# A change to a kernel

A Trainium2 kernel in Tile. Each change is traced through the code before it is run; then its result is given, and at the end why.

## The inputs

From the reference program:

~~~python
kernel_name = 'mk_prb_d1_jaxref_r4_92c536'
~~~

The reference program's inputs, by name, type and shape:

~~~text
L0_attn_x: float32 [4, 1024, 256]
L0_attn_W_qkv: float32 [256, 768]
L0_attn_b_qkv: float32 [768]
L0_attn_W_out: float32 [256, 256]
L0_attn_b_out: float32 [256]
L0_ffn_w_gate: float32 [16, 256]
L0_ffn_w1_e: float32 [16, 128, 256]
L0_ffn_w3_e: float32 [16, 128, 256]
L0_ffn_w2_e: float32 [16, 256, 128]
L0_ffn_w1_s: float32 [256, 256]
L0_ffn_w3_s: float32 [256, 256]
L0_ffn_w2_s: float32 [256, 256]
~~~

## The kernel

This version passes the check below. Parts that the changes do not touch are left out, as marked.

~~~python
from contextlib import ExitStack
import concourse.bass as bass
import concourse.tile as tile
from concourse import mybir
from concourse.masks import make_identity
from concourse._compat import with_exitstack
F32 = mybir.dt.float32
I32 = mybir.dt.int32
AF = mybir.ActivationFunctionType
ALU = mybir.AluOpType
AX = mybir.AxisListType
PSUM = bass.MemoryType.PSUM
P = 128
B, T, C = 4, 1024, 256
H, DH = 16, 16
NC_ = C // P
TT = T // P
NT = B * TT
NG = H // 4
E, F = 16, 128
FS = 256
G, EG = 4, 4
TOPK_G, TOPK = 2, 4
VS = DH + 1
VW = H * VS + 16
HALF = 512
QT = 4
SL = 256
R = SL // P
PAIRS = (NT * P * TOPK // P + E - 1 + R - 1) // R
TILES = PAIRS * R
SLOTS = TILES * P
WE = 2 * NC_ * F + C
STEPS = B * NG * 2 * TT
PROJECT = 29
ROUTE_FROM = 9
PUT_FROM = 33
TILES_FROM = 98
SHARED = ((10, 36),)
GET_AHEAD = 3
FILL_FROM, FILLS = 9, 8
FFN_AHEAD = 3
@with_exitstack
def kernel_body(
    ctx: ExitStack,
    tc: tile.TileContext,
    x: bass.AP,
    w_qkv: bass.AP,
    b_qkv: bass.AP,
    w_out: bass.AP,
    b_out: bass.AP,
    w_gate: bass.AP,
    w1: bass.AP,
    w3: bass.AP,
    w2: bass.AP,
    w1s: bass.AP,
    w3s: bass.AP,
    w2s: bass.AP,
    cos: bass.AP,
    sin: bass.AP,
    out: bass.AP,
):
    nc = tc.nc
    xf = x.rearrange("b t c -> (b t) c")
    outf = out.rearrange("b t c -> (b t) c")
    keep = ctx.enter_context(tc.tile_pool(name="keep", bufs=1))
    dram = ctx.enter_context(tc.tile_pool(name="dram", bufs=1, space=bass.MemoryType.DRAM))
    banks = ctx.enter_context(tc.tile_pool(name="banks", bufs=8, space=PSUM))
    k = Kit(tc, banks)
    k.ident = keep.tile([P, P], F32, name="ident")
    make_identity(nc, k.ident)
    power = keep.tile([P, QT], F32, name="power")
    nc.gpsimd.memset(power, -0.5)
    k.slot_i = keep.tile([P, NT, TOPK], I32, name="slot_i")
    k.wk = keep.tile([P, NT, TOPK], F32, name="wk")
    k.tile_e = keep.tile([P, TILES], I32, name="tile_e")
    wqkv_sb = keep.tile([P, NC_, 3 * C + E], F32, name="wqkv_sb")
    bqk_sb = keep.tile([P, 2 * C], F32, name="bqk_sb")
    bv_sb = keep.tile([P, NC_], F32, name="bv_sb")
    wout_sb = keep.tile([P, NC_, C], F32, name="wout_sb")
    cos_sb = keep.tile([P, TT, DH], F32, name="cos_sb")
    sin_sb = keep.tile([P, TT, DH], F32, name="sin_sb")
    k.bo_sb = keep.tile([P, C], F32, name="bo_sb")
    k.w1s_sb = keep.tile([P, NC_, FS], F32, name="w1s_sb")
    k.w3s_sb = keep.tile([P, NC_, FS], F32, name="w3s_sb")
    k.w2s_sb = keep.tile([P, FS // P, C], F32, name="w2s_sb")
    k.xnd = dram.tile([NT * P, C], F32, name="xnd")
    k.xnTd = dram.tile([B, P, NC_, T], F32, name="xnTd")
    k.xs = dram.tile([SLOTS, C], F32, name="xs")
    k.ys = dram.tile([SLOTS, C], F32, name="ys")
    k.we = dram.tile([E * P, WE], F32, name="we")
    k.acc = dram.tile([NT * P, C], F32, name="acc")
    k.xf, k.outf = xf, outf
    att = Attention(ctx, k, wqkv_sb, bqk_sb, bv_sb, wout_sb, cos_sb, sin_sb)
    k.xnTp = ctx.enter_context(tc.tile_pool(name="xnTp", bufs=2))
    xnT = {}
    rt = tc.tile_pool(name="rt", bufs=1, side="right")
    rt_pool = rt.__enter__()
    logits = rt_pool.tile([P, NT, E], F32, name="logits", tag="logits")
    ff = ctx.enter_context(tc.tile_pool(name="ff", bufs=2))
    norm = Norm(k, att, ff, keep, logits, power)
    att.logits = logits
    wg_sb = wqkv_sb[:, :, 3 * C :]
    nc.scalar.dma_start(out=wg_sb, in_=w_gate.rearrange("(c p) e -> p c e", p=P))
    wg8 = keep.tile([P, NC_, P // E, E], F32, name="wg8")
    nc.scalar.copy(wg8, wg_sb.unsqueeze(2).to_broadcast([P, NC_, P // E, E]))
    norm.wg8 = wg8.rearrange("p c r e -> p c (r e)")
    nc.scalar.dma_start(out=k.bo_sb, in_=b_out.partition_broadcast(P))
    nc.scalar.dma_start(out=bv_sb, in_=b_qkv[2 * C :].rearrange("(c p) -> p c", p=P))
    norm.load(0)
    norm.load(1)
    k.sp(wqkv_sb[:, :, : 3 * C], w_qkv.rearrange("(c p) f -> p c f", p=P))
    k.sp(bqk_sb, b_qkv[: 2 * C].partition_broadcast(P))
    k.sp(cos_sb, cos.rearrange("(t p) d -> p t d", p=P))
    k.sp(sin_sb, sin.rearrange("(t p) d -> p t d", p=P))
    for q in range(2, NT // QT):
        norm.load(q)
    att.xnT = xnT = norm.xnT
    norm.first(0)
    norm.first(1)
    norm.turn(0, 0)
    norm.turn(0, 1)
    stats, powers = norm.stats_later()
    for t in range(TT + 2):
        if t in (2, 3):
            norm.turn(1, t - 2)
        if t == 3:
            norm.store(0)
            norm.store(1)
        if t < TT:
            att.product(0, t)
        if t >= 6:
            att.max_round(0, 0, 2 * (t - 6))
        if t >= 2:
            att.turn_unit(0, t - 2)
            for _ in range(7):
                if stats:
                    stats.pop(0)()
        if t < TT:
            att.rotate(0, t)
    assert not stats
    with tc.issue_after(k.rotary):
        for power_of in powers:
            power_of()
    norm.scale(2)
    for qt in range(4):
        att.max_round(0, 0, 2 * qt + 1)
    att.max_off(0, 0, 0)
    def weights():
        nc.scalar.dma_start(out=k.w1s_sb, in_=w1s.rearrange("(c p) f -> p c f", p=P))
        nc.scalar.dma_start(out=k.w3s_sb, in_=w3s.rearrange("(c p) f -> p c f", p=P))
        nc.scalar.dma_start(out=k.w2s_sb, in_=w2s.rearrange("(c p) h -> p c h", p=P))
        k.sp(wout_sb, w_out.rearrange("(c p) f -> p c f", p=P))
    def fill(n):
        if n == 0:
            k.zero = ff.tile([P, QT, C], F32, name="zero", tag="st")
            nc.gpsimd.memset(k.zero, 0.0)
        i0, i1 = n * PAIRS // FILLS, (n + 1) * PAIRS // FILLS
        ins = nc.scalar.dma_start(
            out=k.xs[i0 * SL : i1 * SL, :].rearrange("(i p r) c -> p i (r c)", p=P, r=R),
            in_=k.zero[:, :R, :].rearrange("p r c -> p (r c)").unsqueeze(1).to_broadcast(
                [P, i1 - i0, R * C]
            ),
        )
        tc.keep_in_program_order(ins)
    k.at_step = {1: weights}
    for n in range(FILLS):
        k.at_step[FILL_FROM + 2 * n] = lambda n=n: fill(n)
    of_e = k.we.rearrange("(e p) f -> p e f", p=P)
    def line_up(n):
        if n < 2 * NC_:
            i, c = divmod(n, NC_)
            w = (w1, w3)[i][c * P : (c + 1) * P, :].rearrange("p (e f) -> p e f", f=F)
            to = of_e[:, :, n * F : (n + 1) * F]
        else:
            w = w2.rearrange("p (e f) -> p e f", f=C)
            to = of_e[:, :, 2 * NC_ * F :]
        nc.scalar.dma_start(out=to, in_=w)
    for n in range(5):
        k.at_step[FILL_FROM + 2 * FILLS + 3 * n] = lambda n=n: line_up(n)
    beside = Beside(k, xnT, ff)
    routing_tensor = []
    routing = route(k, rt_pool, logits, routing_tensor)
    shared = beside.shared_units()
    n_put = NT * TOPK
    done = {"shared": 0}
    tiles, ex = None, None
    def pieces(step):
        nonlocal tiles
        now = norm.pieces(step, att.own(step))
        while routing_tensor:
            now.append(routing_tensor.pop(0))
        due = 0
        if SHARED[0][0] <= step:
            due = min(SHARED[0][1], 1 + (step - SHARED[0][0]) * 3 // 7)
        if tiles is not None and not tiles:
            due = min(len(shared), SHARED[0][1] + (step - TILES_FROM - PAIRS) * 2 // 5)
        while done["shared"] < due:
            now.append(shared[done["shared"]])
            done["shared"] += 1
        if step == TILES_FROM:
            tiles = beside.expert_units(ex.enter_context(ex_pool()))
        if tiles:
            now.append(tiles.pop(0))
            if not tiles:
                done["tiles"] = step
        return now
    def ex_pool():
        return tc.tile_pool(name="ex", bufs=2, side="right")
    def advance():
        nonlocal routing
        if routing is not None and next(routing, "end") == "end":
            routing = None
            rt.__exit__(None, None, None)
    ex = ExitStack()
    now = pieces(0)
    for step in range(STEPS):
        beside.tick()
        norm.moves(step)
        if step in k.at_step:
            with tc.issue_after(k.last_exp):
                k.at_step[step]()
        bits = []
        if routing is not None and step >= ROUTE_FROM:
            bits += [advance] * (1 if step >= PUT_FROM else 2 if k.ranking else 3)
        if step >= PUT_FROM and beside.put_next < n_put:
            assert k.slots_known
            bits[:0] = [beside.put] * 2
        if step > done.get("tiles", STEPS):
            if beside.got == 0:
                ex.close()
                beside.rows = att.rows = ctx.enter_context(
                    tc.tile_pool(name="gp", bufs=4, side="right")
                )
            for _ in range(2 if step < STEPS - 2 * TT else 1):
                bits += [beside.get, beside.add]
        then = pieces(step + 1) if step + 1 < STEPS else []
        att.step(now, bool(then), bits)
        now = then
    beside.flush()
    att.last_steps()
class Kit:
    def __init__(self, tc, banks):
        self.tc, self.nc, self.banks = tc, tc.nc, banks
        self.last_sp = self.last_exp = None
        self.ranking = self.slots_known = False
        self.summed = 0
    def pe(self, ins):
        self.tc.keep_in_program_order(ins)
    def bank(self, shape, name):
        return self.banks.tile(shape, F32, name=name, tag="b")
    def sp(self, out, in_):
        ins = self.nc.sync.dma_start(out=out, in_=in_)
        self.tc.keep_in_program_order(ins)
        self.last_sp = ins.ins
    def paced(self, ins):
        self.tc.add_manual_dep(
            ins,
            self.pace.name,
            mybir.DependencyInfo(mybir.DependencyClass.Sync, mybir.DependencyReason.DATA),
            reason="pace",
        )
    def rows(self, dram, t, n):
        return dram[t * P : (t + n) * P, :].rearrange("(t p) c -> p t c", p=P)
class Norm:
    def __init__(self, k, att, ff, keep, logits, power):
        self.k, self.nc, self.att, self.ff = k, k.nc, att, ff
        self.logits, self.power = logits, power
        self.less = keep.tile([P, NT], F32, name="less")
        self.sq = keep.tile([P, NT], F32, name="sq")
        self.x4, self.xnT, self.part, self.lg = {}, {}, {}, {}
        self.mv, self.rstd, self.off = {}, {}, {}
    def load(self, q):
        k, att = self.k, self.att
        if q < 2:
            self.x4[q] = att.one.tile([P, QT, C], F32, name=f"x4_{q}", tag=("oc", "acc")[q])
        elif q < 6:
            of = att.qT if q < 4 else att.kT
            if q % 2 == 0:
                of[1, 0] = att.three.tile(
                    [P, 2, T], F32, name=f"qkT_{q}", tag="qT" if q < 4 else "kT"
                )
            self.x4[q] = of[1, 0][:, q % 2, :].rearrange("p (i c) -> p i c", i=QT)
        else:
            self.x4[q] = self.ff.tile([P, QT, C], F32, name=f"x4_{q}", tag="st")
        k.sp(self.x4[q], k.rows(k.xf, q * QT, QT))
    def stats(self, q):
        nc, ff = self.nc, self.ff
        mv = self.mv[q] = ff.tile([P, QT, 2], F32, name=f"mv_{q}", tag="mv")
        for i in range(QT):
            st = ff.tile([P, nc.vector.BN_STATS_DIM], F32, name=f"st_{q}_{i}", tag="bn", bufs=4)
            nc.vector.bn_stats(out=st, in_=self.x4[q][:, i, :])
            nc.vector.bn_aggr(out=mv[:, i, :], in_=st)
        rstd = self.rstd[q] = ff.tile([P, QT], F32, name=f"rstd_{q}", tag="rstd", bufs=8)
        keep = self.k.tc.keep_in_program_order
        keep(nc.gpsimd.tensor_scalar_add(mv[:, :, 1], mv[:, :, 1], 1e-5))
        keep(nc.gpsimd.tensor_tensor(rstd, mv[:, :, 1], self.power, ALU.pow))
    def stats_later(self):
        nc, ff = self.nc, self.ff
        other = [
            self.att.pes.tile([P, HALF], F32, name=f"other_{i}", tag="es")[:, j * C : (j + 1) * C]
            for i in range(2)
            for j in range(2)
        ]
        out, powers = [], []
        def total(q, i):
            n = q * QT + i
            nc.scalar.activation(
                other[n % 2], self.x4[q][:, i, :], AF.Identity, accum_out=self.less[:, n : n + 1]
            )
        def square(q, i):
            n = q * QT + i
            nc.scalar.activation(
                other[2 + n % 2], self.x4[q][:, i, :], AF.Square,
                bias=self.less[:, n : n + 1], accum_out=self.sq[:, n : n + 1],
            )
        def mean(q):
            less = self.less[:, q * QT : (q + 1) * QT]
            nc.gpsimd.tensor_scalar_mul(less, less, -1.0 / C)
        keep = self.k.tc.keep_in_program_order
        def power(q):
            at = slice(q * QT, (q + 1) * QT)
            sq = self.sq[:, at]
            keep(nc.gpsimd.tensor_scalar(sq, sq, 1.0 / C, 1e-5, ALU.mult, ALU.add))
            rstd = self.rstd[q] = ff.tile([P, QT], F32, name=f"rstd_{q}", tag="rstd", bufs=8)
            keep(nc.gpsimd.tensor_tensor(rstd, sq, self.power, ALU.pow))
            off = self.off[q] = ff.tile([P, QT], F32, name=f"off_{q}", tag="off", bufs=6)
            keep(nc.gpsimd.tensor_tensor(off, self.less[:, at], rstd, ALU.mult))
        last = NT // QT
        for q in range(2, last + 1):
            if q < last:
                out += [lambda q=q, i=i: total(q, i) for i in range(QT)] + [lambda q=q: mean(q)]
            if q > 2:
                out += [lambda q=q, i=i: square(q - 1, i) for i in range(QT)]
                powers.append(lambda q=q: power(q - 1))
        return out, powers
    def first(self, q):
        nc = self.nc
        self.stats(q)
        for i in range(QT):
            x = self.x4[q][:, i, :]
            nc.vector.tensor_scalar(
                x, x, self.mv[q][:, i, 0:1], self.rstd[q][:, i : i + 1], ALU.subtract, ALU.mult
            )
    def scale(self, q):
        nc = self.nc
        for i in range(QT):
            x = self.x4[q][:, i, :]
            nc.scalar.activation(
                x, x, AF.Identity,
                bias=self.off[q][:, i : i + 1], scale=self.rstd[q][:, i : i + 1],
            )
    def store(self, q):
        k = self.k
        k.sp(k.rows(k.xnd, q * QT, QT), self.x4[q])
    def turn(self, q, pair):
        nc, k = self.nc, self.k
        b, hf = divmod(q, 2)
        if hf == 0 and pair == 0 and b < 2:
            self.xnT[b] = k.xnTp.tile([P, NC_, T], F32, name=f"xnT_{b}", tag="xnT")
        if pair == 0:
            if b < 2:
                self.part[q] = self.xnT[b][:, :, hf * HALF : (hf + 1) * HALF]
            else:
                self.part[q] = self.att.one.tile(
                    [P, NC_, HALF], F32, name=f"xnTq_{q}", tag=("oc", "acc")[hf]
                )
        pt = k.bank([P, NC_, 2, P], f"pt_{q}_{pair}")
        for i in range(2):
            for c in range(NC_):
                k.pe(
                    nc.tensor.transpose(
                        pt[:, c, i, :], self.x4[q][:, 2 * pair + i, c * P : (c + 1) * P], k.ident
                    )
                )
        nc.scalar.copy(
            self.part[q][:, :, pair * 2 * P : (pair + 1) * 2 * P],
            pt.rearrange("p c i n -> p c (i n)"),
        )
    def gate(self, q):
# ... lines 381 to 389 left out
        lg = self.ff.tile([P, R, C], F32, name=f"lg_{q}", tag="y", bufs=3)
        self.lg[q] = lg.rearrange("p r c -> p (r c)")
        nc.scalar.copy(self.lg[q], ps)
    def logits_of(self, q):
        nc, k = self.nc, self.k
        ps = k.bank([P, QT, P], f"plg_{q}")
        for i in range(QT):
            k.pe(nc.tensor.transpose(ps[:, i, :], self.lg[q][:, i * P : (i + 1) * P], k.ident))
        nc.vector.tensor_copy(self.logits[:, q * QT : (q + 1) * QT, :], ps[:, :, :E])
    def moves(self, step):
        k = self.k
        q = step + 3
        if q < NT // QT:
            with k.tc.issue_after(k.last_exp or k.pace):
                self.scale(q)
        if step + 2 < NT // QT:
            self.store(step + 2)
        if 4 <= step + 1 < NT // QT:
            b, hf = divmod(step + 1, 2)
            k.sp(k.xnTd[b][:, :, hf * HALF : (hf + 1) * HALF], self.part[step + 1])
    def pieces(self, step, own):
        out = []
        if step + 2 < NT // QT:
            out += [lambda: self.turn(step + 2, 0), lambda: self.turn(step + 2, 1)]
        if 2 <= step < NT // QT:
            out.append(lambda: self.logits_of(step))
        if own:
            out.append(own.pop(0))
        if 2 <= step + 1 < NT // QT:
            out.append(lambda: self.gate(step + 1))
        return out + own
def route(k, one, logits, tensor):
    nc = k.nc
# ... lines 423 to 425 left out
    def tile_(shape, name, tag=None, bufs=None):
        return one.tile(shape, F32, name=name, tag=tag or name, bufs=bufs)
    with k.tc.issue_after(k.rotary):
        before = tile_([P, P], "before")
# ... lines 430 to 436 left out
        step_i = one.tile([P, ns], I32, name="step_i")
# ... lines 438 to 440 left out
        tile_i = one.tile([P, TILES], I32, name="tile_i")
# ... lines 442 to 468 left out
    yield
    nc.vector.tensor_tensor(lo, s4[:, :, :, 0], s4[:, :, :, 1], ALU.min)
    yield
    best = tile_([P, 3, n], "best", tag="msk")
    gs, g2, g3 = best[:, 0, :], best[:, 1, :], best[:, 2, :]
    nc.vector.tensor_tensor(gs, hi[:, :, 0], hi[:, :, 1], ALU.max)
    nc.vector.tensor_tensor(g2, hi[:, :, 0], hi[:, :, 1], ALU.min)
    yield
    nc.vector.tensor_tensor(g3, lo[:, :, 0], lo[:, :, 1], ALU.max)
# ... lines 478 to 480 left out
    def rank(dst, vals, m, tag, eng):
        for d in range(1, m):
            ge = tile_([P, NT, m - d], f"ge_{tag}_{d}", tag="ge", bufs=2)
            nc.vector.tensor_tensor(ge, vals[:, :, : m - d], vals[:, :, d:], ALU.is_ge)
            eng.tensor_tensor(dst[:, :, d:], dst[:, :, d:], ge, ALU.add)
            eng.tensor_tensor(dst[:, :, : m - d], dst[:, :, : m - d], ge, ALU.subtract)
            yield
# ... lines 488 to 494 left out
    def each(a):
        return a.rearrange("p t g -> p (t g)").unsqueeze(2).to_broadcast([P, n, EG])
    m3 = msk.rearrange("p t (g e) -> p (t g) e", g=G)
    s3 = sc.rearrange("p t (g e) -> p (t g) e", g=G)
# ... lines 499 to 508 left out
    sel = tile_([P, NT, E], "sel", tag="msk")
    nc.vector.tensor_single_scalar(sel, rk, float(TOPK), op=ALU.is_lt)
    yield
    flat = sel.rearrange("p t e -> p (t e)")
# ... lines 513 to 515 left out
    def by_tile():
        ps = k.bank([P, nb, P], "per_ps")
        for b in range(nb):
            k.pe(
                nc.tensor.matmul(
                    ps[:, b, :], lhsT=flat[:, b * P : (b + 1) * P], rhs=ones, start=True, stop=True
                )
            )
        nc.scalar.copy(per, ps)
        tensor.append(add_up)
# ... lines 526 to 554 left out
    tensor.append(by_tile)
    while not ahead:
        yield
    yield
# ... lines 559 to 591 left out
    def take(vals, dst):
        for i in range(TOPK):
            of = tile_([P, NT, E], f"of_{i}", tag="ge", bufs=2)
            nc.vector.scalar_tensor_tensor(of, rk, float(i), vals, ALU.is_equal, ALU.mult)
            yield
            nc.vector.tensor_reduce(out=dst[:, :, i], in_=of, axis=AX.X, op=ALU.add)
            yield
    slot_k = tile_([P, NT, TOPK], "slot_k", tag="allow")
    yield from take(slot, slot_k)
    nc.vector.tensor_copy(k.slot_i, slot_k)
    k.slots_known = True
    yield
    ended = [tile_([P, TILES], f"ended_{i}") for i in range(2)]
    nc.gpsimd.memset(ended[0], 0.0)
    for e in range(E):
        nc.vector.scalar_tensor_tensor(
            ended[(e + 1) % 2], tile_f, end[:, e : e + 1], ended[e % 2], ALU.is_ge, ALU.add
        )
        yield
    nc.vector.tensor_single_scalar(tile_f, ended[E % 2], float(E - 1), op=ALU.min)
    nc.vector.tensor_copy(k.tile_e, tile_f)
    yield
    wk = k.wk
    yield from take(sc, wk)
    wsum = tile_([P, NT], "wsum")
    nc.vector.tensor_reduce(out=wsum, in_=wk, axis=AX.X, op=ALU.add)
    nc.vector.tensor_scalar_add(wsum, wsum, 1e-6)
    yield
    nc.vector.reciprocal(wsum, wsum)
    yield
    nc.vector.tensor_tensor(wk, wk, wsum.unsqueeze(2).to_broadcast([P, NT, TOPK]), ALU.mult)
class Beside:
    def __init__(self, k, xnT, ff):
        self.k, self.nc, self.tc, self.xnT, self.ff = k, k.nc, k.tc, xnT, ff
        self.rows4, self.held, self.later = {}, [], []
        self.got = self.put_next = 0
        self.back = {1}
        self.yg = self.sum = None
    def tick(self):
        due, self.later = self.later, []
        for f in due:
            f()
    def flush(self):
        while self.later or self.held:
            if self.held:
                self.add()
            self.tick()
    def hidden(self, xT, ws, tag):
        nc, k = self.nc, self.k
        ph = k.bank([P, 2, SL], f"ph_{tag}")
        share = SL // len(ws)
        for n in range(2):
            for r, w in enumerate(ws):
                at = slice(r * share, (r + 1) * share)
                for c in range(NC_):
                    k.pe(
                        nc.tensor.matmul(
                            ph[:, n, at], lhsT=w[n][:, c, :], rhs=xT[:, c, at],
                            start=(c == 0), stop=(c == NC_ - 1),
                        )
                    )
        th = self.ff.tile([P, SL], F32, name=f"th_{tag}", tag="th")
        nc.scalar.activation(th, ph[:, 0, :], AF.Tanh, scale=0.5)
        nc.vector.scalar_tensor_tensor(th, th, 1.0, ph[:, 0, :], ALU.add, ALU.mult)
        gu = self.ff.tile([P, SL], F32, name=f"gu_{tag}", tag="gu", bufs=3)
        nc.vector.tensor_tensor(gu, th, ph[:, 1, :], ALU.mult)
        return gu
    def shared_units(self):
        units = []
        for blk in range(NT * P // SL):
            units += self.shared_block(blk)
        return units
    def shared_block(self, blk):
        k, nc = self.k, self.nc
        b, at = divmod(blk * SL, T)
        st = {"gu": []}
        def first(c):
            def run():
                if c == 0:
                    st["x"] = self.ff.tile([P, R, C], F32, name=f"xb_{blk}", tag="y", bufs=3)
                    k.sp(st["x"], k.rows(k.xf, blk * R, R))
                    nc.gpsimd.tensor_tensor(
                        st["x"], st["x"], k.bo_sb.unsqueeze(1).to_broadcast([P, R, C]), ALU.add
                    )
                if at == 0 and c == 0:
                    self.want(b)
                fs = slice(c * P, (c + 1) * P)
                st["gu"].append(
                    self.hidden(
                        self.xnT[b][:, :, at : at + SL],
                        [(k.w1s_sb[:, :, fs], k.w3s_sb[:, :, fs])], f"s{blk}_{c}",
                    )
                )
            return run
        def last():
            po = k.bank([P, R, C], f"pso_{blk}")
            for r in range(R):
                for c in range(FS // P):
                    k.pe(
                        nc.tensor.matmul(
                            po[:, r, :],
                            lhsT=st["gu"][c][:, r * P : (r + 1) * P],
                            rhs=k.w2s_sb[:, c, :],
                            start=(c == 0), stop=(c == FS // P - 1),
                        )
                    )
            nc.vector.scalar_tensor_tensor(st["x"], po, 0.5, st["x"], ALU.mult, ALU.add)
            self.later.append(lambda: k.sp(k.rows(k.acc, blk * R, R), st["x"]))
        return [first(0), first(1), last]
    def want(self, b):
        for n in range(1, B):
            if n not in self.back and n <= b + 1:
                self.reload(n)
    def reload(self, b):
        k = self.k
        self.back.add(b)
        self.xnT[b] = k.xnTp.tile([P, NC_, T], F32, name=f"xnTb_{b}", tag="xnT")
        k.sp(self.xnT[b], k.xnTd[b])
    def fetch(self, q):
        k = self.k
        self.rows4[q] = self.ff.tile([P, QT, C], F32, name=f"rows_{q}", tag="st")
        k.sp(self.rows4[q], k.rows(k.xnd, q * QT, QT))
    def put(self):
        k, nc, tc = self.k, self.nc, self.tc
        i = self.put_next
        self.put_next += 1
        t, kk = divmod(i, TOPK)
        q = t // QT
        if i == 0:
            self.fetch(0)
            self.fetch(1)
        elif i % (QT * TOPK) == 0 and q + 1 < NT // QT:
            self.fetch(q + 1)
        put = nc.gpsimd.indirect_dma_start(
            out=k.xs,
            out_offset=bass.IndirectOffsetOnAxis(ap=k.slot_i[:, t, kk : kk + 1], axis=0),
            in_=self.rows4[q][:, t % QT, :],
            in_offset=None,
        )
        k.paced(put.ins)
        tc.add_to_no_dep_group("put", put.ins)
        tc.declare_no_dep(put.ins, group="put", reason="rows of their own")
    def expert_units(self, ex):
        k, nc, tc = self.k, self.nc, self.tc
        got, xTs, gus = {}, {}, {}
        def load(i):
            with tc.issue_after(k.last_sp):
                xg = ex.tile([P, R, C], F32, name=f"xg_{i}", tag="xg")
                nc.sync.dma_start(
                    out=xg, in_=k.xs[i * SL : (i + 1) * SL, :].rearrange("(r p) c -> p r c", r=R)
                )
                w = ex.tile([P, R, WE], F32, name=f"w_{i}", tag="w", bufs=3)
                for r in range(R):
                    n = i * R + r
                    e = nc.sync.value_load(k.tile_e[0:1, n : n + 1], min_val=0, max_val=E - 1)
                    last = nc.sync.dma_start(out=w[:, r, :], in_=k.we[bass.ds(e * P, P), :])
            k.last_sp = last.ins
            got[i] = (xg, w)
        def turn(i):
            xg = got[i][0]
            pt = k.bank([P, NC_, R, P], f"ext_{i}")
            for c in range(NC_):
                for r in range(R):
                    k.pe(nc.tensor.transpose(pt[:, c, r, :], xg[:, r, c * P : (c + 1) * P], k.ident))
            xT = self.ff.tile([P, QT, C], F32, name=f"xT_{i}", tag="st")
            xTs[i] = xT[:, :NC_, :]
            nc.scalar.copy(xTs[i], pt.rearrange("p c r n -> p c (r n)"))
        def outer(i):
            py = k.bank([P, R, C], f"exy_{i}")
            for r in range(R):
                k.pe(
                    nc.tensor.matmul(
                        py[:, r, :], lhsT=gus[i][:, r * P : (r + 1) * P],
                        rhs=got[i][1][:, r, 2 * NC_ * F :], start=True, stop=True,
                    )
                )
            y = self.ff.tile([P, R, C], F32, name=f"y_{i}", tag="y", bufs=3)
            nc.scalar.activation(y, py, AF.Copy, scale=0.5)
            self.later.append(
                lambda: k.sp(
                    k.ys[i * SL : (i + 1) * SL, :].rearrange("(r p) c -> p r c", r=R), y
                )
            )
        def gate_and_up(i):
            gu = 2 * NC_ * F
            return [
                got[i][1][:, r, :gu].rearrange("p (n c f) -> n p c f", n=2, c=NC_) for r in range(R)
            ]
        def pair_of(i):
            def run():
                if i == 0:
                    for n in range(FFN_AHEAD - 1):
                        load(n)
                    turn(0)
                if i:
                    outer(i - 1)
                if i + FFN_AHEAD - 1 < PAIRS:
                    load(i + FFN_AHEAD - 1)
                if i + 1 < PAIRS:
                    turn(i + 1)
                gus[i] = self.hidden(xTs[i], gate_and_up(i), f"r{i}")
            return run
        return [pair_of(i) for i in range(PAIRS)] + [lambda: outer(PAIRS - 1)]
    def get(self):
        k, nc, tc = self.k, self.nc, self.tc
        if self.got == NT * TOPK:
            return
        t, kk = divmod(self.got, TOPK)
        self.got += 1
        if kk == 0:
            self.yg = self.rows.tile([P, TOPK, C], F32, name=f"yg_{t}", tag="yg", bufs=3)
            self.sum = self.rows.tile([P, 1, C], F32, name=f"sum_{t}", tag="sum")
            k.sp(self.sum, k.rows(k.acc, t, 1))
        get = nc.gpsimd.indirect_dma_start(
            out=self.yg[:, kk, :],
            out_offset=None,
            in_=k.ys,
            in_offset=bass.IndirectOffsetOnAxis(ap=k.slot_i[:, t, kk : kk + 1], axis=0),
        )
        k.paced(get.ins)
        self.held.append((t, kk, self.yg, self.sum))
    def add(self):
        k, nc = self.k, self.nc
        if len(self.held) <= GET_AHEAD and self.got < NT * TOPK:
            return
        if not self.held:
            return
        t, kk, yg, sm = self.held.pop(0)
        nc.vector.scalar_tensor_tensor(
            sm[:, 0, :], yg[:, kk, :], k.wk[:, t, kk : kk + 1], sm[:, 0, :], ALU.mult, ALU.add
        )
        if kk == TOPK - 1:
            to = k.acc if t >= NT - TT else k.outf
            def store():
                k.sp(k.rows(to, t, 1), sm)
                k.summed = t + 1
            self.later.append(store)
class Attention:
    def __init__(self, ctx, k, wqkv_sb, bqk_sb, bv_sb, wout_sb, cos_sb, sin_sb):
        tc = k.tc
        nc = self.nc = k.nc
        self.k = k
        self.wqkv_sb, self.bqk_sb, self.bv_sb, self.wout_sb = wqkv_sb, bqk_sb, bv_sb, wout_sb
        self.cos_sb, self.sin_sb = cos_sb, sin_sb
        one = self.one = ctx.enter_context(tc.tile_pool(name="at1", bufs=1))
        self.two = ctx.enter_context(tc.tile_pool(name="at2", bufs=2))
        self.three = ctx.enter_context(tc.tile_pool(name="at3", bufs=3))
        self.pes = ctx.enter_context(tc.tile_pool(name="at_e", bufs=10))
        self.pads = []
        for i in range(2):
            pad = one.tile([P, 2 * H, 32], F32, name=f"pad_{i}")
            nc.gpsimd.memset(pad, 0.0)
            nc.gpsimd.memset(pad[:, H:, DH : DH + 1], 1.0)
            self.pads.append(pad)
        self.mxs = []
        for i in range(3):
            mx = one.tile([P, 4, 4, 32], F32, name=f"mx_{i}")
            nc.gpsimd.memset(mx, 0.0)
            self.mxs.append(
                (mx[:, :, :, DH : DH + 1], one.tile([P, 4, 4, 1], F32, name=f"mx2_{i}"), mx)
            )
        self.mx_at = 0
        self.qT, self.kT, self.vv, self.q2, self.mx_of, self.o_tok = {}, {}, {}, {}, {}, {}
        self.av, self.accs, self.stores = {}, {}, []
        self.groups = [(b, g) for b in range(B) for g in range(NG)]
        self.at = 0
        self.late, self.then = [], []
    def project_unit(self, b, t):
        self.product(b, t)
        self.rotate(b, t)
    def product(self, b, t):
        nc, k = self.nc, self.k
        if t == 0:
            for gp in range(2):
                if (b, gp) in self.qT:
                    continue
                self.qT[b, gp] = self.three.tile([P, 2, T], F32, name=f"qT_{b}_{gp}", tag="qT")
                self.kT[b, gp] = self.three.tile([P, 2, T], F32, name=f"kT_{b}_{gp}", tag="kT")
            self.vv[b] = self.two.tile([P, TT, VW], F32, name=f"vv_{b}", tag="vv")
            ones = self.vv[b][:, :, : H * VS].rearrange("p t (h d) -> p t h d", d=VS)
            nc.gpsimd.memset(ones[:, :, :, DH:], 1.0)
            nc.gpsimd.memset(self.vv[b][:, :, H * VS :], 1.0)
        n0 = t * P
        ps = [k.bank([P, HALF], f"pqk_{b}_{t}"), k.bank([P, C + E], f"pv_{b}_{t}")]
        for half, w in ((0, HALF), (1, C if b else C + E)):
            for c in range(NC_):
                k.pe(
                    nc.tensor.matmul(
                        ps[half][:, :w],
                        lhsT=self.xnT[b][:, c, n0 : n0 + P],
                        rhs=self.wqkv_sb[:, c, half * HALF : half * HALF + w],
                        start=(c == 0),
                        stop=(c == NC_ - 1),
                    )
                )
        if b == 0:
            qk, rot = [
                self.pes.tile([P, HALF], F32, name=f"{n}_{b}_{t}", tag="es").rearrange(
                    "p (h d) -> p h d", d=DH
                )
                for n in ("qk", "rot")
            ]
        else:
            qk, rot = [
                self.two.tile([P, 2 * H, DH], F32, name=f"{n}_{b}_{t}", tag=n, bufs=1)
                for n in ("qk", "rot")
            ]
        nc.vector.tensor_tensor(qk.rearrange("p h d -> p (h d)"), ps[0], self.bqk_sb, ALU.add)
        nc.scalar.copy(
            self.vv[b][:, t, : H * VS].rearrange("p (h d) -> p h d", d=VS)[:, :, :DH],
            ps[1][:, :C].rearrange("p (h d) -> p h d", d=DH),
        )
        if b == 0:
            nc.scalar.copy(self.logits[:, t, :], ps[1][:, C:])
        self.qk = qk, rot
    def rotate(self, b, t):
        nc, (qk, rot) = self.nc, self.qk
        hd = DH // 2
        eng = nc.vector if b == 0 and t % 2 == 0 else nc.gpsimd
        pad = self.pads[t % 2]
        for d0, s0 in ((0, hd), (hd, 0)):
            eng.tensor_tensor(
                rot[:, :, d0 : d0 + hd],
                qk[:, :, s0 : s0 + hd],
                self.sin_sb[:, t, d0 : d0 + hd].unsqueeze(1).to_broadcast([P, 2 * H, hd]),
# ... lines 917 to 922 left out
    def fold(self):
        nc, k = self.nc, self.k
        ps = k.bank([P, C], "pbv")
        same = self.two.tile([P, NC_, P], F32, name="bv_same", tag="rot", bufs=1)
# ... lines 927 to 973 left out
    def max_off(self, b, g, qh):
# ... lines 975 to 984 left out
        self.q2[b, g, qh] = self.three.tile([P, HALF], F32, name=f"q2_{b}_{g}_{qh}", tag="q2")
# ... lines 986 to 991 left out
    def exp_one(self, b, g, s, j):
# ... lines 993 to 1005 left out
        e = self.pes.tile([P, HALF], F32, name=f"es_{b}_{g}_{s}_{j}", tag="es")
        k.last_exp = nc.scalar.activation(e, ps, AF.Exp, scale=DH**-0.5).ins
        return e
    def av_part(self, half):
        nc, k = self.nc, self.k
        b, g, s, es, part = self.late[0]
        qh, kc = divmod(s, TT)
        if kc == 0 and part == 0:
            self.av[b, g, qh] = k.bank([P, HALF], f"av_{b}_{g}_{qh}")
        av = self.av[b, g, qh]
        cols = slice(0, HALF) if half == 2 else slice(half * SL, (half + 1) * SL)
        for j in range(4):
            h = 4 * g + j
            k.pe(
                nc.tensor.matmul(
# ... lines 1021 to 1023 left out
                    start=(kc == 0),
                    stop=(kc == TT - 1 and half > 0),
                )
            )
        self.late[0][4] += 1 + half // 2
        if self.late[0][4] < 2:
            return
        self.late.pop(0)
        if kc == TT - 1:
            oT = self.one.tile([P, HALF], F32, name=f"oT_{b}_{g}_{qh}", tag="oT")
            nc.scalar.copy(oT, av)
            self.then.append(lambda: self.normalise(b, g, qh, oT))
    def normalise(self, b, g, qh, oT):
        nc, k = self.nc, self.k
        if (b, qh) not in self.o_tok:
            self.o_tok[b, qh] = self.one.tile([P, 4, C], F32, name=f"ot_{b}_{qh}", tag=f"ot{qh}")
# ... lines 1040 to 1046 left out
        rd = self.two.tile([P, 4, 4], F32, name=f"rd_{b}_{g}_{qh}", tag="rd")
# ... lines 1048 to 1054 left out
    def fetch_acc(self, b, qh):
        k = self.k
        t1 = b * TT + qh * 4 + 4
        assert b + 1 < B or k.summed >= t1
        if b + 1 < B or qh == 0:
            self.accs[b, qh] = self.one.tile([P, 4, C], F32, name=f"acc_{b}_{qh}", tag="acc")
        else:
            self.accs[b, qh] = self.rows.tile([P, 4, C], F32, name=f"acc_{b}_{qh}", bufs=1)
        k.sp(self.accs[b, qh], k.rows(k.acc, b * TT + qh * 4, 4))
    def finish(self, b, qh):
        nc, k = self.nc, self.k
        oc = self.one.tile([P, NC_, 4, P], F32, name=f"oc_{b}_{qh}", tag="oc")
        def turn():
            for c in range(NC_):
                pt = k.bank([P, 4, P], f"pf_{b}_{qh}_{c}")
                for i in range(4):
                    k.pe(
                        nc.tensor.transpose(
                            pt[:, i, :], self.o_tok[b, qh][:, i, c * P : (c + 1) * P], k.ident
                        )
                    )
                nc.scalar.copy(oc[:, c], pt)
        def product():
            acc = self.accs[b, qh]
            for pr in range(2):
# ... lines 1080 to 1092 left out
                nc.vector.tensor_tensor(part, part, py, ALU.add)
            to = k.outf if b == B - 1 else k.acc
            self.stores.append(lambda: k.sp(k.rows(to, b * TT + qh * 4, 4), acc))
        return turn, product
    def max_round(self, b, g, s):
        for j in range(4):
            self.max_one(b, g, s, j)
    def projects(self, at):
        b, r = divmod(at + B * NG * 2 * TT - PROJECT, NG * 2 * TT)
        b -= B - 1
        return (b, r // 2) if b < B and b > 0 and r < 2 * TT and r % 2 == 0 else None
    def own(self, at):
        n, s = divmod(at, 2 * TT)
        b, g = self.groups[n]
        out = []
        if n == 0 and s < 7:
            for r in (s,) if s < 6 else (6, 7):
                out.append(lambda r=r: self.max_round(b, g, TT + r))
        if at == 9:
            out.append(self.fold)
        if s == (7 if n == 0 else 2):
            out.append(lambda: self.max_off(b, g, 1))
        if s == 10 and n + 1 < len(self.groups):
            out.append(lambda: self.max_off(*self.groups[n + 1], 0))
        if s % 8 == 3 and at > 3:
            out.append(lambda: self.then.pop(0)())
        if self.projects(at):
            out.append(lambda: self.project_unit(*self.projects(at)))
        if self.projects(at - 3):
            out.append(lambda: self.turn_unit(*self.projects(at - 3)))
        if g == 0 and b > 0 and s == 5:
            self.parts = self.finish(b - 1, 1)
            out.append(self.parts[0])
        last = 13 if b + 1 < B else 14
        if g == NG - 1 and s == last:
            self.parts = self.finish(b, 0)
            out.append(self.parts[0])
        if g == 0 and b > 0 and s == 6 or g == NG - 1 and s == last + 1:
            out.append(self.parts[1])
        return out
    def step(self, units, more, bits):
        k = self.k
        n, s = divmod(self.at, 2 * TT)
        self.at += 1
        b, g = self.groups[n]
        nxt = self.groups[n + 1] if n + 1 < len(self.groups) else None
        while self.stores:
            self.stores.pop(0)()
        bits, n_bits, hooks = list(bits), len(bits), 0
        def hook(ins):
            nonlocal hooks
            k.pace = ins
            hooks += 1
            with k.tc.issue_after(ins):
                while bits and 4 * (n_bits - len(bits)) < n_bits * hooks:
                    bits.pop(0)()
        def between():
            for unit in units:
                unit()
            if self.late and self.late[0][4]:
                self.av_part(1)
        es = [None] * 4
        for first in range(2):
            for j in range(4):
# ... lines 1157 to 1160 left out
                elif j % 2 == first:
                    es[j] = self.exp_one(b, g, s, j)
                else:
                    self.max_one(*nxt, s, j)
                    hook(k.pace)
            if first == 0:
                between()
        if self.late:
            whole = more or nxt is None or self.late[0][2] % TT == 0
            self.av_part(2 if whole else 0)
        self.late.append([b, g, s, es, 0])
        if g == NG - 1:
            if s == (7 if b + 1 < B else 12):
                self.fetch_acc(b, 0)
            if s == 15 and b + 1 < B:
                self.fetch_acc(b, 1)
    def last_steps(self):
        b = B - 1
        self.fetch_acc(b, 1)
        while self.late:
            self.av_part(1 if self.late[0][4] else 2)
        while self.stores:
            self.stores.pop(0)()
        while self.then:
            self.then.pop(0)()
        for turn_or_product in self.finish(b, 1):
            turn_or_product()
        while self.stores:
            self.stores.pop(0)()
def _rope_tables():
    import numpy as np
    d = np.arange(0, DH, 2, dtype=np.float32) / np.float32(DH)
    inv = (np.float32(1.0) / np.power(np.float32(10000.0), d)).astype(np.float32)
    f = np.arange(T, dtype=np.float32)[:, None] * inv[None, :]
    c, s = np.cos(f), np.sin(f)
    return (
        np.concatenate([c, c], axis=1).astype(np.float32),
        np.concatenate([-s, s], axis=1).astype(np.float32),
    )
def kernel(**inputs):
# ... lines 1201 to 1203 left out
    def a(name):
        return np.asarray(inputs["L0_" + name])
    cos, sin = _rope_tables()
    given = {
# ... lines 1208 to 1224 left out
    for name, v in given.items():
        v = np.ascontiguousarray(v)
        arrays[f"in_{name}_dram"] = v
        args.append(
            nc.dram_tensor(
# ... lines 1230 to 1232 left out
    args.append(nc.dram_tensor("out_0_dram", (B, T, C), F32, kind="ExternalOutput").ap())
    with tile.TileContext(nc) as tc:
        kernel_body(tc, *args)
    r = run_bass_kernel_spmd(nc, [arrays], core_ids=[0])
    return r.results[0]["out_0_dram"]
~~~

## The check

Each version is built for the chip and then run in the instruction-level simulator with its race detector on. The run must end, and the outputs must be finite and agree with the reference within bounds. A version can fail by a data race, a semaphore race, a deadlock, NaN or inf, wrong values, a read of memory that it has not written, or a refusal by the build. The simulator fills memory that was never written with NaN and refuses most reads of bytes that still belong to an earlier tile. Tile gives a tile its slot at its first write; tiles of one tag take their slots in the order in which the code first writes them, while other ready work may be reordered; a deadlock over slots is found when the kernel is built.

## Change 1, to the kernel above

~~~diff
--- before.py
+++ after.py
@@ -35,8 +35,9 @@
 PROJECT = 29
 ROUTE_FROM = 9
 PUT_FROM = 33
-TILES_FROM = 98
-SHARED = ((10, 36),)
+PUT_MORE = 46
+TILES_FROM, TILE_STEPS = 81, 98
+SHARED_FROM, SHARED_FIRST = 10, 28
 GET_AHEAD = 3
 FILL_FROM, FILLS = 9, 8
 FFN_AHEAD = 3
@@ -183,7 +184,7 @@
     routing = route(k, rt_pool, logits, routing_tensor)
     shared = beside.shared_units()
     n_put = NT * TOPK
-    done = {"shared": 0}
+    done = {"shared": 0, "halves": 0}
     tiles, ex = None, None
     def pieces(step):
         nonlocal tiles
@@ -191,17 +192,20 @@
         while routing_tensor:
             now.append(routing_tensor.pop(0))
         due = 0
-        if SHARED[0][0] <= step:
-            due = min(SHARED[0][1], 1 + (step - SHARED[0][0]) * 3 // 7)
+        if SHARED_FROM <= step:
+            due = min(SHARED_FIRST, 1 + (step - SHARED_FROM) * 3 // 7)
         if tiles is not None and not tiles:
-            due = min(len(shared), SHARED[0][1] + (step - TILES_FROM - PAIRS) * 2 // 5)
+            due = min(len(shared), SHARED_FIRST + (step - TILES_FROM - TILE_STEPS) * 2 // 5)
         while done["shared"] < due:
             now.append(shared[done["shared"]])
             done["shared"] += 1
         if step == TILES_FROM:
             tiles = beside.expert_units(ex.enter_context(ex_pool()))
         if tiles:
-            now.append(tiles.pop(0))
+            due = 1 + (step - TILES_FROM) * (2 * PAIRS) // TILE_STEPS
+            while tiles and done["halves"] < due:
+                now.append(tiles.pop(0))
+                done["halves"] += 1
             if not tiles:
                 done["tiles"] = step
         return now
@@ -225,7 +229,7 @@
             bits += [advance] * (1 if step >= PUT_FROM else 2 if k.ranking else 3)
         if step >= PUT_FROM and beside.put_next < n_put:
             assert k.slots_known
-            bits[:0] = [beside.put] * 2
+            bits[:0] = [beside.put] * (2 if step < PUT_MORE else 3)
         if step > done.get("tiles", STEPS):
             if beside.got == 0:
                 ex.close()
@@ -713,6 +717,8 @@
         k.sp(self.rows4[q], k.rows(k.xnd, q * QT, QT))
     def put(self):
         k, nc, tc = self.k, self.nc, self.tc
+        if self.put_next == NT * TOPK:
+            return
         i = self.put_next
         self.put_next += 1
         t, kk = divmod(i, TOPK)
@@ -777,7 +783,7 @@
             return [
                 got[i][1][:, r, :gu].rearrange("p (n c f) -> n p c f", n=2, c=NC_) for r in range(R)
             ]
-        def pair_of(i):
+        def around(i):
             def run():
                 if i == 0:
                     for n in range(FFN_AHEAD - 1):
@@ -789,9 +795,15 @@
                     load(i + FFN_AHEAD - 1)
                 if i + 1 < PAIRS:
                     turn(i + 1)
+            return run
+        def inner(i):
+            def run():
                 gus[i] = self.hidden(xTs[i], gate_and_up(i), f"r{i}")
             return run
-        return [pair_of(i) for i in range(PAIRS)] + [lambda: outer(PAIRS - 1)]
+        units = []
+        for i in range(PAIRS):
+            units += [around(i), inner(i)]
+        return units + [lambda: outer(PAIRS - 1)]
     def get(self):
         k, nc, tc = self.k, self.nc, self.tc
         if self.got == NT * TOPK:
~~~

### Trace

1. The diff, hunk by hunk.
   - Constants: `PUT_MORE = 46`, `TILES_FROM, TILE_STEPS = 81, 98`, `SHARED_FROM, SHARED_FIRST = 10, 28` (the old cap was 36).
   - `done` gains `"halves"`.
   - `pieces`: new caps for the shared units (tags `y`, `th`, `gu`, DRAM `acc`), and expert units paced by `due`.
   - Put bits: three per step from step 46 (DRAM `xs`, tag `st`).
   - `put`: returns early at `NT * TOPK`.
   - `pair_of` is split into `around` (load, turn, outer) and `inner` (hidden). Tags `xg`, `w`, `st`, `y`, `th`, `gu` and the PSUM tag `b` are involved.

2. Constants. NT = 32, so PAIRS = (128 + 15 + 1) // 2 = 72. STEPS = 4·4·2·8 = 256. Shared units: 16 blocks × 3 = 48. Block n has units 3n, 3n+1 and 3n+2, and covers row tiles 2n and 2n+1.

3. Puts. Steps 33 to 45 give 13·2 = 26. The remaining 102 at three per step take 34 steps, 46 to 79. 102 divides by 3, so the new early return is not needed. Prefetch: `rows_{q+1}` is traced at i = 16q, with two `st` buffers. Rows_{q-1}'s last put is i = 16q-1, traced earlier, so its slot can be freed. The first `xT_0` (tag `st`) is traced at step 81, after the last put at 79. This closes.

4. Does pool `ex` open on the right side while `rt` is still open? `pieces(81)` runs at step 80. `assert k.slots_known` must hold at step 33. After that flag `route` has about 1 + 16 + 1 + 8 + 3 yields, one advance per step from 33, so it ends near step 63 and `rt.__exit__` comes before step 80. `k.tile_e` is also written by then. `line_up` runs at steps 25 to 37, before the first load of `k.we`. Closed.

5. Expert units. There are 2·72 + 1 = 145. At step 81 due = 1, so `around(0)` runs: load(0), load(1), turn(0), load(2), turn(1). At step 82 due = 1 + 144//98 = 2, giving `inner(0)`. At step 83 due = 1 + 288//98 = 3, giving `around(1)`: outer(0), load(3), turn(2). `w` has 3 buffers: `w_3` needs `w_0` free, whose last reader is outer(0), traced before load(3). `xg` has 2 buffers: `xg_2` follows turn(0). `xT_2` is written in `around(1)` while `xT_0` was read by `inner(0)` earlier, and `xT_1` is live: two slots suffice. Middle, step 130: due = 1 + 49·144//98 = 73, which is `around(36)` as the last unit. Last: (step − 81)·144//98 = 144 needs step 179, so `done["tiles"]` = 179.

6. Shared units in the first phase: `min(28, 1 + (step-10)*3//7)`. At step 10 it is 1, at step 66 it is 25 and at step 73 it is 28. So units 0 to 27 run: blocks 0 to 8 complete, and unit 27, which is `first(0)` of block 9. That unit creates `xb_9` (tag `y`, bufs 3) and `gu_s9_0` (tag `gu`, bufs 3), held until block 9's `last`.

7. Can these held slots deadlock the expert tiles? Slots come from a free pool, so two `y` and two `gu` slots remain. `gu_r{i}` is read by `outer(i)` in `around(i+1)`, before `inner(i+1)`. `y_i` is stored at the next tick. Two of each are enough, so no cycle follows from the printed lines.

8. `reload(3)` is reached by unit 24 at step 66 through `want(2)`, and takes the slot of `xnT_1`. Projections for b = 1 run at 29 to 44; b = 2 at 93 to 108 from `xnT_2`; b = 3 at 157 to 172 from `xnT_3`. This closes.

9. Shared units in the second phase: `due = min(48, 28 + (step - 179) * 2 // 5)`, once `tiles` is empty. Step 180: 28. Step 181: 28. Step 182: 29. Step 183: 28 + 8//5 = 29. Step 184: 30. Step 187: 31. Step 189: 32. Step 191: 28 + 24//5 = 32. Step 192: 33. All 48 are due at step 229.

10. Who reads `acc`, and when? In `Attention.step`, `if g == NG - 1:` with `if s == (7 if b + 1 < B else 12): self.fetch_acc(b, 0)`, and `if s == 15 and b + 1 < B: self.fetch_acc(b, 1)`. For b = 0 this is steps 55 and 63. At 55 due is 1 + 135//7 = 20, at least the 6 units of blocks 0 and 1. For b = 1, steps 119 and 127, blocks 4 to 7 need 24 units and 28 are done. For b = 2, group 11 begins at step 176, so the reads fall at steps 183 and 191.

11. Are the b = 2 rows written by then? `fetch_acc(2, 0)` reads `k.rows(k.acc, 16, 4)`, tiles 16 to 19, blocks 8 and 9. Block 9's `last` is unit 29, which needs due = 30, first met at step 184; its store goes through `self.later` and is traced at the tick of step 185. The read is traced at the end of step 183. Tiles 18 and 19 of `acc` have no earlier writer: the others are the store made by `finish(2, 0)` after this fetch, and the store in `add`, which targets `acc` only for t ≥ 24. The assert `b + 1 < B or k.summed >= t1` passes for b = 2 by its first clause.

12. `fetch_acc(2, 1)` at step 191 reads tiles 20 to 23, blocks 10 and 11, which need 36 units; 32 are run by then. Block 10's `last` is unit 32, run at step 192. All four tiles are unwritten. Old timing ran 36 units in the first phase, covering b = 0, 1, 2, so it met these reads.

13. Could scheduling move the shared store ahead of the read? Dependencies follow the traced order, so the later store is a write after the read and must wait for it; `k.sp` also keeps these DMAs in program order. The read meets never-written DRAM on every schedule. Part of `finish` is left out, but it uses `acc = self.accs[b, qh]` and stores that tile to `k.acc`, so the content would also reach the output.

14. The tail. Gets start at step 180: 60 steps × 2 = 120, then 8 more at 240 to 247. Adds finish at 250 and the store is traced at 251, so `summed` = 32 before `fetch_acc(3, 0)` at 252, which needs 28. The hook lines in the last group are partly left out; the margin does not change the finding. For b = 3 the shared blocks end at 229, but the sum load of t = 24 is get 96, at step 228. Unit 38 (block 12) runs when due = 39, (step−179)·2//5 = 11, at step 207, before that. t = 30 is get 120, at step 240, after 229. These close.

15. Ranking. The certain fault is the read of `acc` tiles 18 and 19 at step 183, before anything has written them, followed by tiles 20 to 23 at step 191. It comes from the cap of 28 with a resumption only after step 179. The forecast is a failure by a read of never-written memory; the NaN that would spread to the output is its consequence. The slots, pools and put counts close.

Verdict before the run: it reads memory that it has not written, or goes out of bounds (chance of passing: 3 in 100).

### Result

The version produced NaN or inf.

~~~text
NonfiniteError: acc_88 has 65536 nan elements, 50%
~~~

## Trying a fix

Steps 10 to 12 of the trace found this. The 65536 NaN elements, 50% of a `[P, 4, C]` tile, match tiles 18 and 19 in `fetch_acc(2, 0)`. `SHARED_FIRST` at 36 units covers batches 0 to 2 in the first phase; a faster resumption after step 179 would be tighter against steps 183 and 191.

~~~diff
--- before.py
+++ after.py
@@ -38,5 +38,5 @@
 PUT_MORE = 46
 TILES_FROM, TILE_STEPS = 81, 98
-SHARED_FROM, SHARED_FIRST = 10, 28
+SHARED_FROM, SHARED_FIRST = 10, 36
 GET_AHEAD = 3
 FILL_FROM, FILLS = 9, 8
~~~

Unit 35 now runs at step 92, before both reads of batch 2, and unit 47 at step 209, before the sum load at 228. New is the overlap of shared and expert units in steps 81 to 92. Live tiles stay within three `gu` (two shared, one expert) and two of three `y`, and units of either kind release slots in traced order. Batches 2 and 3 keep their `xnT` slots. The paced expert halves and the puts are kept; a left-out line remains a small risk. Chance of passing: 88 in 100.

The patched version passed the check.

The run confirms order and values in the simulator; the patched version was not run on a chip. The patch cures the fault, while eight shared units, 28 to 35, return to the first phase: the cap is 36 again, as before the change, so the lowering of the cap is given up whole. The paced expert halves and three puts per step stay, though no run tested either alone. A further assert in `fetch_acc` could cover b < 3, but it would need a count of the shared blocks stored: `k.summed` counts the sums, which for b < 3 come after the fetch.

## Why change 1 failed

The code itself sets the rule: every row of `k.acc` that `fetch_acc` loads must have been stored by its shared block at an earlier place in the trace. A later store is ordered behind that load and cannot supply it. Before the change the cap of 36 protected batches 0 to 2; the assert checks only b = 3.

A chip would be harmed too (not run): the code gives the DMA bytes without the residual and shared term, whatever DRAM holds there.

The trace in hindsight. Steps 9 to 12 decided it, and their counts hold. Step 15's "the forecast is a failure by a read of never-written memory" names the mechanism, and the message reports that read of `acc` as NaN.

Step 8 is false in "Projections for b = 1 run at 29 to 44; b = 2 at 93 to 108" and "b = 3 at 157 to 172": `r % 2 == 0` with r < 16 gives last steps 43, 107 and 171.

Step 4's "1 + 16 + 1 + 8 + 3 yields" counts one too many. The lines after `k.slots_known = True` are all printed and hold 1 + 16 + 1 + 8 + 2 = 28 yields, so with the flag set before step 33 `route` ends by step 60, not "near step 63". The step at which the flag is set rests on omitted lines, but `assert k.slots_known` runs while the kernel is traced, and both versions got past it at step 33.

That pass does not settle step 7, because a cap of 36 ends on a whole block and holds no `xb` or `gu` slot after it. For step 7 the failing version itself is the evidence: it was built without a deadlock over slots and reached the simulator.

To carry over. When a change lowers a cap or delays a paced stream of producers, compute the step at which each DRAM row is stored and compare it with the fixed step of its reader, for every batch, including those that an assert exempts.
